# A change to a kernel

A Trainium2 kernel in raw Bass. Each change is traced through the code before it is run; then its result is given, and at the end why.

## The inputs

From the reference program:

~~~python
kernel_name = 'mk_xattn_ffn_d1_seqx_r2_c08a36'
~~~

The reference program's inputs, by name, type and shape:

~~~text
x: float32 [8, 512, 512]
ctx_1024: float32 [8, 120, 512]
mask_BxS2_ik0: int32 [8, 120]
L0_xattn_Wq: float32 [512, 512]
L0_xattn_bq: float32 [512]
L0_xattn_Wk: float32 [512, 512]
L0_xattn_bk: float32 [512]
L0_xattn_Wv: float32 [512, 512]
L0_xattn_bv: float32 [512]
L0_xattn_Wo: float32 [512, 512]
L0_xattn_bo: float32 [512]
L0_ffn_w_gate: float32 [2048, 512]
L0_ffn_w_up: float32 [2048, 512]
L0_ffn_w_down: float32 [512, 2048]
~~~

## The kernel

This version passes the check below. Parts that the changes do not touch are left out, as marked.

~~~python
from contextlib import ExitStack
import numpy as np
import concourse.bass as bass
from concourse import mybir
F32 = mybir.dt.float32
F32R = mybir.dt.float32r
F16 = mybir.dt.float16
BF16 = mybir.dt.bfloat16
I32 = mybir.dt.int32
ALU = mybir.AluOpType
ACT = mybir.ActivationFunctionType
AX_X = mybir.AxisListType.X
P = 128
B, S, D = 8, 512, 512
SK = 120
H, DH = 16, 32
F = 2048
KC = D // P
TT = S // P
HG = 4
G = H // HG
NS = B * G
FU = F // 512
UNITS = 3 * FU
CHUNKS = 2 * UNITS
CW = KC * 512 // 2
NEG = -2.0**66
LN_EPS = 1e-5
Q_EPS = 1e-5
ROUND = 1.5 * 2.0**23
HALF = 1536.0
MAGIC = ROUND + 0x6600
X1W = D + 1
assert G == TT and HG * DH == P
class Lin:
    def __init__(self, c, a=0, reg=None):
        self.c, self.a, self.reg = c, a, reg
    def __add__(self, n):
        return Lin(self.c + n, self.a, self.reg)
    def __sub__(self, n):
        return self + -n
    def __mul__(self, n):
        return Lin(self.c * n, self.a * n, self.reg)
    def __floordiv__(self, n):
        assert self.a % n == 0
        return Lin(self.c // n, self.a // n, self.reg)
    def __gt__(self, n):
        return bool(self.a) or self.c > n
    @property
    def even_odd(self):
        assert self.a % 2 == 0
        return self.c % 2
    @property
    def value(self):
        return self.reg * self.a + self.c if self.a else self.c
def count(n):
    if isinstance(n, Lin):
        assert n.c > 0, n.c
        return n.value
    return n
def held(eng, n):
    n = count(n)
    return n if isinstance(n, int) else eng.to_reg(n)
# ... lines 64 to 71 left out
def unit_place(u):
    return (8, 10, 4, 6, 9, 11, 5, 7, 0, 1, 2, 3)[u]
def build(nc, x, ctx_t, mask_row, wq, wk, wv, wo, bq, bk, bv, bo, w_all, out):
    with ExitStack() as stack:
        base = (nc.sbuf_base + 31) // 32 * 32
        arena_bytes = 205 * 1024
        stack.enter_context(nc.sbuf_tensor("arena", [P, arena_bytes], mybir.dt.uint8))
        cursor = [base]
        def place(name, shape, dt, at=None):
            size = int(np.prod(shape[1:])) * (2 if dt in (F16, BF16) else 4)
            if at is None:
                at = cursor[0]
                cursor[0] += (size + 31) // 32 * 32
                assert cursor[0] <= base + arena_bytes, name
            t = nc.alloc_sbuf_tensor_at(name, list(shape), dt, offset=at)
            return t, at + (size + 31) // 32 * 32
        def sb(name, shape, dt=F32):
            return place(name, shape, dt)[0]
# ... lines 90 to 96 left out
        assert cursor[0] - region_w == UNITS * 4096
        w_tern, _ = place("w_tern", [P, UNITS, KC, 512], BF16, region_w)
        region_t = cursor[0]
        xn_hi.append(sb("xn_hi1", [P, KC, S], F32R))
        xn_lo.append(sb("xn_lo1", [P, KC, S], F32R))
        hid_t, at = place("hid_t", [P, 2, F // P, P], BF16, region_t)
        gate, at = place("gate", [P, 2, 512], F32, at)
        y_out, at = place("y_out", [P, 2, D], F32, at)
        assert at <= cursor[0]
        wo_sb = sb("wo_sb", [P, KC, D])
        x_in = sb("x_in", [P, 4, D])
        x_res = sb("x_res", [P, 4, D])
        q_hi = sb("q_hi", [P, S], F32R)
        q_lo = sb("q_lo", [P, S], F32R)
        k_hi = sb("k_hi", [P, 4, P], F32R)
        k_lo = sb("k_lo", [P, 4, P], F32R)
        v_sb = sb("v_sb", [P, 4, P])
        ctx_sb = sb("ctx_sb", [P, 2, KC, SK])
        probs = sb("probs", [P, HG, S])
        rden16 = sb("rden16", [P, 16])
        rden = sb("rden", [P, S])
        att_t = sb("att_t", [P, 2, G, S])
        wq_sb = att_t[:, 1]
        x1 = sb("x1", [P, 4, X1W])
        xq = sb("xq", [P, 2, D], BF16)
        z = sb("z", [P, 4, D])
        part = sb("part", [P, HG * 16])
        m_neg = sb("m_neg", [P, 32])
        mm = sb("mm", [P, 32], F32R)
        spread = sb("spread", [P, 16, 32], F32R)
        pick = sb("pick", [P, HG, P], F32R)
        ones_row = sb("ones_row", [P, S], F32R)
        mask_rows = sb("mask_rows", [P, B, P], F32R)
        region_h = cursor[0]
        w_raw = sb("w_raw", [P, 2, CW])
        w_t = sb("w_t", [P, 2, CW], BF16)
        sb("region_h_rest", [P, CW])
        w_abs, at = place("w_abs", [P, 4, CW], F32, region_h)
        assert at <= cursor[0]
        hid, at = place("hid", [P, 2, F], F32, region_h)
        assert at <= cursor[0]
        xq_b = sb("xq_b", [P, 4, KC, P], BF16)
        region_b = cursor[0]
        x1_b = sb("x1_b", [P, 4, X1W])
        neg_in, at = place("neg_in", [P, B, SK], I32, region_b)
        assert at <= cursor[0]
        ident = sb("ident", [P, P])
        ident16 = sb("ident16", [P, P], F16)
        ones = sb("ones", [P, P])
        near = sb("near", [P, 16])
        head_a = sb("head_a", [P, HG])
        head_b = sb("head_b", [P, HG])
        consts = sb("consts", [P, 6])
        bq_sb = sb("bq_sb", [P, G])
# ... lines 151 to 174 left out
        bank = [stack.enter_context(nc.psum_tensor(f"bank{i}", [P, 512], F32)) for i in range(8)]
        SC, PJ, OX, PV, DEN = bank[0:4], bank[4], bank[5], bank[6], bank[7]
        GB, UB, HB, YB = bank[0:2], bank[2:4], bank[4:6], bank[6:8]
        x1_d = nc.dram_tensor("x1_d", [NS, P, X1W], F32)
        xq_d = nc.dram_tensor("xq_d", [NS, P, D], BF16)
        w_d = nc.dram_tensor("w_d", [UNITS, P, KC * 512], BF16)
        def sem(name):
            return stack.enter_context(nc.semaphore(name))
        mask_in, bias_in, bvo_in = sem("mask_in"), sem("bias_in"), sem("bvo_in")
        wq_in, wk_in, wv_in, wo_in = sem("wq_in"), sem("wk_in"), sem("wv_in"), sem("wo_in")
# ... lines 185 to 192 left out
        w_tern_in = [sem(f"w_tern_in{u}") for u in range(UNITS)]
        xq_b_in = [sem(f"xq_b_in{k}") for k in range(4)]
        x1_b_in = [sem(f"x1_b_in{k}") for k in range(4)]
        y_stored = [sem(f"y_stored{k}") for k in range(2)]
        xt_done, q_proj, kv_proj = sem("xt_done"), sem("q_proj"), sem("kv_proj")
        scores, max_turned, max_taken = sem("scores"), sem("max_turned"), sem("max_taken")
        pv_done, o_proj, xq_turned, w_sum = sem("pv_done"), sem("o_proj"), sem("xq_turned"), sem("w_sum")
        gu_done, hid_turned, y_done = sem("gu_done"), sem("hid_turned"), sem("y_done")
        wq_hi_out, xn_hi_out, q_hi_out, k_hi_out = sem("wq_hi_out"), sem("xn_hi_out"), sem("q_hi_out"), sem("k_hi_out")
        probs_out, z_out, zr_out, xq_out = sem("probs_out"), sem("z_out"), sem("zr_out"), sem("xq_out")
        w_round, w_t_out, w_abs_act = sem("w_round"), sem("w_t_out"), sem("w_abs_act")
        gate_out, hid_rounded, hid_t_out = sem("gate_out"), sem("hid_rounded"), sem("hid_t_out")
        ln1_step, xn_first = sem("ln1_step"), sem("xn_first")
        wq_lo_out, xn_lo_out, q_lo_out, k_lo_out = sem("wq_lo_out"), sem("xn_lo_out"), sem("q_lo_out"), sem("k_lo_out")
        v_out, part_out, m_out, m_hi_out, m_lo_out = (
            sem("v_out"), sem("part_out"), sem("m_out"), sem("m_hi_out"), sem("m_lo_out"))
        den_step, att_out, x1_out, ln2_step, z_step = (
            sem("den_step"), sem("att_out"), sem("x1_out"), sem("ln2_step"), sem("z_step"))
        w_abs_dve, setup_dve, pick_out, w_step = sem("w_abs_dve"), sem("setup_dve"), sem("pick_out"), sem("w_step")
        hid_out, hid_max, h_step, y_out_s = sem("hid_out"), sem("hid_max"), sem("h_step"), sem("y_out_s")
        setup_pool, rstd1_step, xn_out = sem("setup_pool"), sem("rstd1_step"), sem("xn_out")
        spread_out, res_out, rstd2_step, s_gu_out = (
            sem("spread_out"), sem("res_out"), sem("rstd2_step"), sem("s_gu_out"))
        IDENT_DONE, POOL_SETUP = 10, 32
        block = stack.enter_context(nc.Block())
        @block.sync
        def _(sp):
            x_tiles = x.rearrange("b (j p) d -> (b j) p d", p=P)
            out_tiles = out.rearrange("b (j p) d -> (b j) p d", p=P)
            def load_x(n):
                if n >= 4:
                    sp.wait_ge(xt_done, n - 3)
                sp.dma_start(x_in[:, n % 4, :], x_tiles[n]).then_inc(x_loaded[n % 4], 16)
            def load_ctx(b):
                if b >= 2:
                    sp.wait_ge(kv_proj, (b - 1) * G)
                sp.dma_start(ctx_sb[:, b % 2], ctx_t[b]).then_inc(ctx_loaded[b % 2], 16)
            def load_res(t):
                if t >= 4:
                    sp.wait_ge(x1_out, t - 3)
                sp.dma_start(x_res[:, t % 4, :], x_tiles[t]).then_inc(res_loaded[t % 4], 16)
            def load_abs(n):
                if n >= 4:
                    sp.wait_ge(w_abs_act if n % 2 else w_abs_dve, (n - 4) // 2 + 1)
                sp.dma_start(w_abs[:, n % 4, :], w_all[n]).then_inc(w_abs_in[n % 4], 16)
# ... lines 238 to 245 left out
            def store_tern(n):
                two = n % 2
                sp.wait_ge(w_t_out, n + 1)
                sp.dma_start(w_d[n // 2, :, CW * two:CW * two + CW], w_t[:, two, :]).then_inc(w_stored[two], 16)
            def load_tern(u):
                for k in range(2):
                    sp.wait_ge(w_stored[k], 16 * (u + 1))
                sp.dma_start(w_tern[:, unit_place(u)], w_d[u].rearrange("p (c n) -> p c n", c=KC))\
                    .then_inc(w_tern_in[u], 16)
            def store_x1(t):
                sp.wait_ge(z_step, t * 3 + 2)
                sp.dma_start(x1_d[t], x1[:, t % 4, :]).then_inc(x1_stored[t % 4], 16)
            def store_xq(t):
                sp.wait_ge(xq_out, t + 1)
                sp.dma_start(xq_d[t], xq[:, t % 2, :]).then_inc(xq_stored[t % 2], 16)
            def load_tile(t, four):
                sp.dma_start(xq_b[:, four], xq_d[t.value].rearrange("p (c n) -> p c n", c=KC))\
                    .then_inc(xq_b_in[four], 16)
                sp.dma_start(x1_b[:, four, :], x1_d[t.value]).then_inc(x1_b_in[four], 16)
            def store_y(t, two):
                done = held(sp, t + 1)
                sp.wait_ge(y_out_s, 1)
                sp.wait_ge(y_out_s, done)
                sp.dma_start(out_tiles[t.value], y_out[:, two, :]).then_inc(y_stored[two], 16)
            for n in range(4):
                load_x(n)
            load_ctx(0)
            sp.dma_start(wk_sb[:], wk.rearrange("(c p) n -> p c n", p=P)).then_inc(wk_in, 16)
            load_x(4)
            load_x(5)
            sp.dma_start(wo_sb[:], wo.rearrange("(c p) n -> p c n", p=P)).then_inc(wo_in, 16)
            load_x(6)
            load_ctx(1)
            for n in range(4):
                load_abs(n)
            load_x(7)
            def slot(s):
                if s >= 6:
                    store_x1(s - 6)
                if s >= 7:
                    store_xq(s - 7)
                if s + 8 < NS:
                    load_x(s + 8)
                if 3 <= s < NS:
                    load_res(s - 3)
                if s >= 30:
                    load_res(s - 1)
                if s % G == 0 and 2 <= s // G + 1 < B:
                    load_ctx(s // G + 1)
                if 4 * s + 4 < CHUNKS:
                    for n in range(4 * s + 4, 4 * s + 8):
                        load_abs(n)
                if 0 <= s - 7 < CHUNKS:
                    load_raw(s - 7)
                if 0 <= s - 9 < CHUNKS:
                    store_tern(s - 9)
                if s == 27:
                    sp.wait_ge(q_proj, NS - G)
                    for u in (0, FU, 1, FU + 1):
                        load_tern(u)
                if s == 30:
                    sp.wait_ge(kv_proj, NS)
                    for u in (2, FU + 2, 3, FU + 3):
                        load_tern(u)
                if s == 31:
                    for k in range(4):
                        sp.wait_ge(x1_stored[k], 16)
                    for k in range(2):
                        sp.wait_ge(xq_stored[k], 32)
                    for k in range(4):
                        load_tile(Lin(k), k)
                    sp.wait_ge(q_proj, NS)
                    for u in (2 * FU, 2 * FU + 1):
                        load_tern(u)
            for s in range(NS):
# ... lines 321 to 348 left out
        def _(pool):
            def rstd1_of(n):
                c = slice(n % 4, n % 4 + 1)
                pool.wait_ge(ln1_step, n * 2 + 2)
                nc.gpsimd.tensor_tensor(ve1[:, c], mv1[:, n % 4, 1:2], consts[:, 4:5], ALU.add).then_inc(rstd1_step, 1)
                pool.wait_ge(rstd1_step, n * 2 + 1)
                nc.gpsimd.tensor_tensor(rstd1[:, c], ve1[:, c], consts[:, 0:1], ALU.pow).then_inc(rstd1_step, 1)
            def norm1_apply(n):
                c = n % 4
                pool.wait_ge(rstd1_step, n * 2 + 2)
                nc.gpsimd.tensor_scalar(x_in[:, c, :], x_in[:, c, :], mv1[:, c, 0:1], rstd1[:, c:c + 1],
                                        ALU.subtract, ALU.mult).then_inc(xn_out, 1)
            def residual(t):
                four = t % 4
                if t == 0:
                    pool.wait_ge(bvo_in, 32)
                pool.wait_ge(res_loaded[four], (t // 4) * 16 + 16)
                nc.gpsimd.tensor_tensor(x_res[:, four, :], x_res[:, four, :], bo_sb[:], ALU.add).then_inc(res_out, 1)
            def spread_max(s):
                pool.wait_ge(m_hi_out, s + 1)
                pool.wait_ge(m_lo_out, s + 1)
                if s > 0:
                    pool.wait_ge(max_taken, s * HG)
                nc.gpsimd.tensor_tensor(spread[:], mm[:].unsqueeze(1).broadcast_to([P, 16, 32]),
                                        near[:].unsqueeze(2).broadcast_to([P, 16, 32]), ALU.mult).then_inc(spread_out, 1)
            def rstd2_of(t):
                c = slice(t % 4, t % 4 + 1)
                pool.wait_ge(ln2_step, t * 2 + 2)
                if t >= 4:
                    pool.wait_ge(z_out, t - 3)
                nc.gpsimd.tensor_tensor(ve2[:, c], mv2[:, t % 4, 1:2], consts[:, 4:5], ALU.add).then_inc(rstd2_step, 1)
                pool.wait_ge(rstd2_step, t * 3 + 1)
                nc.gpsimd.tensor_tensor(rstd2[:, c], ve2[:, c], consts[:, 0:1], ALU.pow).then_inc(rstd2_step, 1)
                pool.wait_ge(rstd2_step, t * 3 + 2)
                nc.gpsimd.tensor_scalar(nmr2[:, c], mv2[:, t % 4, 0:1], rstd2[:, c], -1.0, ALU.mult, ALU.mult)\
                    .then_inc(rstd2_step, 1)
            nc.gpsimd.memset(ident[:], 0.0).then_inc(setup_pool, 1)
            nc.gpsimd.memset(ones[:], 1.0).then_inc(setup_pool, 1)
            for k, value in ((0, -0.5), (1, -HALF), (2, -ROUND), (3, MAGIC), (4, LN_EPS), (5, ROUND)):
                nc.gpsimd.memset(consts[:, k:k + 1], value).then_inc(setup_pool, 1)
# ... lines 389 to 404 left out
            for k in range(8):
                pool.wait_ge(setup_pool, done + k)
                nc.gpsimd.affine_select(out=near[:], in_=near[:], compare_op=ALU.not_equal, fill=1.0, base=-16 * k,
                                        pattern=[[-1, 16]], channel_multiplier=1).then_inc(setup_pool, 1)
            done += 8
            for half, head in ((0, head_a), (64, head_b)):
                pool.wait_ge(setup_pool, done)
                nc.gpsimd.affine_select(out=head[:], in_=head[:], compare_op=ALU.is_ge, fill=0.0, base=-half,
                                        pattern=[[-16, HG]], channel_multiplier=1).then_inc(setup_pool, 1)
                pool.wait_ge(setup_pool, done + 1)
                nc.gpsimd.affine_select(out=head[:], in_=head[:], compare_op=ALU.is_ge, fill=0.0, base=half + 15,
                                        pattern=[[16, HG]], channel_multiplier=-1).then_inc(setup_pool, 1)
                done += 2
            pool.wait_ge(setup_pool, done)
            nc.gpsimd.tensor_tensor(head_a[:], head_a[:], head_b[:], ALU.add).then_inc(setup_pool, 1)
            pool.wait_ge(bias_in, 32)
            nc.gpsimd.tensor_scalar(bq_sb[:], bq_sb[:], DH ** -0.5, 0.0, ALU.mult, ALU.add).then_inc(setup_pool, 1)
            assert done + 2 == POOL_SETUP
            for n in (4, 5, 6):
                rstd1_of(n)
                norm1_apply(n)
            def slot(s):
                if s >= 4:
                    residual(s - 4)
                spread_max(s)
                if 5 <= s < 31:
                    rstd2_of(s - 5)
                if s >= 30:
                    rstd2_of(s - 4)
                if s == 31:
                    residual(s - 3)
                if s + 7 < NS:
                    rstd1_of(s + 7)
                    norm1_apply(s + 7)
            for s in range(NS):
                slot(s)
            def steps_of(t, four):
                pool.wait_ge(x1_b_in[four], count(((t - four) // 4) * 16 + 16))
                if (t - 4) * 5 + 5 > 0:
                    pool.wait_ge(h_step, count((t - 4) * 5 + 5))
                nc.gpsimd.tensor_tensor(s_gu[:, four, :], x1_b[:, four, D:X1W].broadcast_to([P, 2]),
                                        w_mean[:, 0:2], ALU.mult).then_inc(s_gu_out, 1)
            steps_of(Lin(0), 0)
            residual(29)
            residual(30)
            residual(31)
            steps_of(Lin(1), 1)
            for t in range(28, NS):
                rstd2_of(t)
            def step(t):
                if t.a or t.c < NS - 2:
                    steps_of(t + 2, (t.c + 2) % 4)
            over_tiles(pool, step)
        @block.tensor
        def _(pe):
            def turn_x(n, where):
# ... lines 461 to 464 left out
                for c in range(KC):
                    mm_ = nc.tensor.transpose(where[:, c * P:(c + 1) * P], x_in[:, n % 4, c * P:(c + 1) * P], ident[:])
                mm_.then_inc(xt_done, 1)
            def project_kv(s, where):
                b, m = s // G, s % G
# ... lines 470 to 477 left out
            def project_q(s, where):
                b, m = s // G, s % G
                pe.wait_ge(xn_lo_out, b * TT + TT)
                for k, (w_part, x_part) in enumerate(((wq_hi, xn_hi), (wq_lo, xn_hi), (wq_hi, xn_lo))):
                    for c in range(KC):
                        mm_ = nc.tensor.matmul(where[:], w_part[:, c, m * P:(m + 1) * P], x_part[b % 2][:, c, :],
                                               start=(k == 0 and c == 0), stop=(k == 2 and c == KC - 1))
                mm_.then_inc(q_proj, 1)
            def head_scores(s):
# ... lines 487 to 496 left out
                for hl in range(HG):
                    row = slice(hl * DH, hl * DH + 1)
                    mm_ = nc.tensor.matmul(SC[hl][:], mask_rows[row, b, :], ones_row[row, :], start=False, stop=True,
                                           tile_position=(hl * DH, 0))
                mm_.then_inc(scores, 1)
            def turn_max(s):
                pe.wait_ge(part_out, s * HG + HG)
                if s >= 7:
                    pe.wait_ge(xq_out, s - 6)
                nc.tensor.transpose(DEN[0:HG * 16, 0:P], part[:], ident[:]).then_inc(max_turned, 1)
            def take_max(s):
                pe.wait_ge(spread_out, s + 1)
                for hl in range(HG):
                    nc.tensor.matmul(SC[hl][:], pick[:, hl, :], spread[:].rearrange("p j t -> p (j t)"),
                                     start=False, stop=True, skip_group_check=True).then_inc(max_taken, 1)
            def value_product(s):
                four = s % 4
                pe.wait_ge(v_out, s + 1)
                pe.wait_ge(probs_out, s * HG + HG)
                if s > 0:
                    pe.wait_ge(att_out, s)
                for hl in range(HG):
                    nc.tensor.matmul(PV[hl * DH:(hl + 1) * DH, :], v_sb[0:SK, four, hl * DH:(hl + 1) * DH],
                                     probs[0:SK, hl, :], start=True, stop=True, tile_position=(0, hl * DH))
                if s + 1 < NS:
                    pe.wait_ge(m_out, s + 2)
                else:
                    pe.wait_ge(xq_out, s - 5)
                for hl in range(HG):
                    mm_ = nc.tensor.matmul(DEN[hl * DH:(hl + 1) * DH, :], ones[0:SK, 0:DH],
                                           probs[0:SK, hl, :], start=True, stop=True, tile_position=(0, hl * DH))
                mm_.then_inc(pv_done, 1)
            def turn_xq(t, where=DEN):
                pe.wait_ge(zr_out, t + 1)
                halves = z[:, t % 4, :].bitcast(F16)
                for c in range(KC):
                    mm_ = nc.tensor.transpose(where[:, c * 64:(c + 1) * 64].bitcast(F16),
                                              halves[:, 2 * c * P:2 * (c + 1) * P:2], ident16[:])
                mm_.then_inc(xq_turned, 1)
            def project_o(t, where):
                b, j = t // TT, t % TT
                if t == 0:
                    pe.wait_ge(wo_in, 16)
                pe.wait_ge(att_out, b * G + G)
                for m in range(G):
                    mm_ = nc.tensor.matmul(where[:], att_t[:, b % 2, m, j * P:(j + 1) * P], wo_sb[:, m, :],
                                           start=(m == 0), stop=(m == G - 1))
                mm_.then_inc(o_proj, 1)
            pe.wait_ge(setup_pool, IDENT_DONE)
            for n in range(4):
                turn_x(n, SC[n])
            pe.wait_ge(wk_in, 16)
            pe.wait_ge(wv_in, 16)
            project_kv(0, OX)
            turn_x(4, PJ)
            project_kv(1, PV)
            pe.wait_ge(wq_hi_out, 1)
            pe.wait_ge(wq_lo_out, 1)
            project_q(0, DEN)
            pe.wait_ge(setup_pool, POOL_SETUP)
            pe.wait_ge(setup_dve, 1)
            pe.wait_ge(pick_out, 1)
            def slot(s):
                head_scores(s)
                if s == 7:
                    pe.wait_ge(w_abs_dve, CHUNKS // 2)
                    pe.wait_ge(w_abs_act, CHUNKS // 2)
                    nc.tensor.matmul(PJ[:, 0:CHUNKS], ones[:], w_sums[:], start=True, stop=True).then_inc(w_sum, 1)
                    pe.wait_ge(w_step, 1)
                if s + 5 < NS:
                    if s == 0:
                        pe.wait_ge(xn_lo_out, 5)
                    turn_x(s + 5, PJ)
                if s + 2 < NS:
                    if s >= 5:
                        pe.wait_ge(x1_out, s - 4)
                    else:
                        pe.wait_ge(v_out, s + 1)
                    project_kv(s + 2, OX)
                if s >= 30:
                    pe.wait_ge(x1_out, s - 4)
                    project_o(s - 4, OX)
                turn_max(s)
                if s > 0:
                    value_product(s - 1)
                else:
                    pe.wait_ge(v_out, 2)
                if s + 1 < NS:
                    if s + 5 < NS:
                        pe.wait_ge(xn_lo_out, s + 6)
                    project_q(s + 1, PJ)
                take_max(s)
                if s >= 6:
                    pe.wait_ge(den_step, (s - 1) * 3 + 1)
                    turn_xq(s - 6)
                if 4 <= s < 30:
                    pe.wait_ge(v_out, s + 3)
                    project_o(s - 4, OX)
            for s in range(NS):
                slot(s)
            def gate_up(t, u, four, pair=None):
                gates, ups = pair or (GB[u % 2], UB[u % 2])
                if u == 0:
                    pe.wait_ge(xq_b_in[four], count(((t - four) // 4) * 16 + 16))
                if t * FU + u - 2 > 0:
                    pe.wait_ge(gate_out, count(t * FU + u - 1))
                if t * FU + u - 2 > 0:
                    pe.wait_ge(hid_out, count(t * FU + u - 1))
                if not t.a and t.c == 0:
                    pe.wait_ge(w_tern_in[u], 16)
                    pe.wait_ge(w_tern_in[FU + u], 16)
                for c in range(KC):
                    nc.tensor.matmul(gates[:], xq_b[:, four, c, :], w_tern[:, unit_place(u), c, :],
                                     start=(c == 0), stop=(c == KC - 1))
                    mm_ = nc.tensor.matmul(ups[:], xq_b[:, four, c, :], w_tern[:, unit_place(FU + u), c, :],
                                           start=(c == 0), stop=(c == KC - 1))
                mm_.then_inc(gu_done, 1)
            def turn_hid(t, half, two):
# ... lines 615 to 618 left out
                for k in range(8):
                    f = 8 * half + k
                    mm_ = nc.tensor.transpose(HB[half][:, k * 64:(k + 1) * 64].bitcast(F16),
                                              halves[:, 2 * f * P:2 * (f + 1) * P:2], ident16[:])
                mm_.then_inc(hid_turned, 1)
            def down(t, two):
                pe.wait_ge(hid_t_out, count(t * 2 + 2))
                if t - 1 > 0:
                    pe.wait_ge(y_out_s, count(t - 1))
                for f in range(F // P):
                    if not t.a and t.c == 0 and f % KC == 0:
                        pe.wait_ge(w_tern_in[2 * FU + f // KC], 16)
                    mm_ = nc.tensor.matmul(YB[two][:], hid_t[:, two, f, :],
                                           w_tern[:, unit_place(2 * FU + f // KC), f % KC, :],
                                           start=(f == 0), stop=(f == F // P - 1))
                mm_.then_inc(y_done, 1)
            pe.wait_ge(q_lo_out, NS)
            pe.wait_ge(x1_out, 28)
            gate_up(Lin(0), 0, 0, (PJ, OX))
            value_product(NS - 1)
            gate_up(Lin(0), 1, 0)
            gate_up(Lin(0), 2, 0)
            pe.wait_ge(den_step, (NS - 1) * 3 + 1)
            turn_xq(26)
            pe.wait_ge(gate_out, 1)
            project_o(28, PJ)
            pe.wait_ge(hid_out, 1)
            project_o(29, OX)
            gate_up(Lin(0), 3, 0)
            pe.wait_ge(x1_out, 29)
            project_o(30, PJ)
            pe.wait_ge(xq_out, 27)
            turn_xq(27)
            pe.wait_ge(x1_out, 30)
            project_o(31, OX)
            def step(t):
# ... lines 655 to 657 left out
                for u in range(FU):
                    if more:
                        gate_up(t + 1, u, nxt)
                    if u in (1, 2):
                        if peeled == 0:
                            pe.wait_ge(x1_out, 30 + u)
                        turn_hid(t, u - 1, t.c % 2)
                    if peeled == 0 and u != 2:
                        pe.wait_ge(xq_out, 28 + (u + 1) // 2)
                        turn_xq(28 + (u + 1) // 2)
                if peeled == 0:
                    pe.wait_ge(att_out, NS)
                if peeled == 1:
                    pe.wait_ge(xq_out, NS)
                down(t, t.c % 2)
                if peeled == 0:
                    pe.wait_ge(xq_out, 31)
                    turn_xq(31)
            over_tiles(pe, step)
        @block.scalar
        def _(act):
            def sum_abs(n):
                act.wait_ge(w_abs_in[n % 4], (n // 4) * 16 + 16)
                nc.scalar.activation(w_abs[:, n % 4, :], w_abs[:, n % 4, :], ACT.Abs,
                                     accum_out=w_sums[:, n:n + 1]).then_inc(w_abs_act, 1)
            def turned_x(n, where):
                b, j = n // TT, n % TT
                act.wait_ge(xt_done, n + 1)
                if b >= 2:
                    act.wait_ge(q_proj, (b - 1) * G)
                nc.scalar.activation(xn_hi[b % 2][:, :, j * P:(j + 1) * P],
                                     where[:].rearrange("p (c t) -> p c t", c=KC), ACT.Identity).then_inc(xn_hi_out, 1)
            def projected_k(s, where):
                act.wait_ge(kv_proj, s + 1)
                if s >= 4:
                    act.wait_ge(scores, s - 3)
                nc.scalar.activation(k_hi[:, s % 4, 0:SK], where[:, 0:SK], ACT.Identity, bias=bk_sb[:, s % G:s % G + 1])\
                    .then_inc(k_hi_out, 1)
            def projected_q(s, where):
                act.wait_ge(q_proj, s + 1)
                if s > 0:
                    act.wait_ge(scores, s)
                nc.scalar.activation(q_hi[:], where[:], ACT.Identity, bias=bq_sb[:, s % G:s % G + 1])\
                    .then_inc(q_hi_out, 1)
            def exponentials(s):
                for hl in range(HG):
                    act.wait_ge(max_taken, s * HG + hl + 1)
                    if hl == 0 and s > 0:
                        act.wait_ge(pv_done, s)
                    nc.scalar.activation(probs[:, hl, :], SC[hl][:], ACT.Exp).then_inc(probs_out, 1)
            def normalised(t):
                four = t % 4
                act.wait_ge(rstd2_step, t * 3 + 3)
                if t >= 4:
                    act.wait_ge(xq_turned, t - 3)
                nc.scalar.activation(z[:, four, :], x1[:, four, 0:D], ACT.Identity, scale=rstd2[:, four:four + 1],
                                     bias=nmr2[:, four:four + 1]).then_inc(z_out, 1)
            def rounded(t):
                four = t % 4
                act.wait_ge(z_step, t * 3 + 3)
                nc.scalar.activation(z[:, four, :], z[:, four, :], ACT.Identity, scale=rq[:, four:four + 1],
                                     bias=consts[:, 3:4]).then_inc(zr_out, 1)
            def turned_xq(t, where=DEN):
                act.wait_ge(xq_turned, t + 1)
                if t >= 2:
                    act.wait_ge(xq_stored[t % 2], (t // 2) * 16)
                nc.scalar.activation(xq[:, t % 2, :], where[:, 0:256].bitcast(F16), ACT.Identity,
                                     bias=consts[:, 1:2]).then_inc(xq_out, 1)
            def ternary(n):
# ... lines 727 to 736 left out
                nc.scalar.activation(w_t[:, two, :], w_raw[:, two, :], ACT.Sign, bias=consts[:, 2:3])\
                    .then_inc(w_t_out, 1)
            nc.scalar.dma_start(wq_sb, wq.rearrange("(c p) n -> p c n", p=P)).then_inc(wq_in, 16)
            nc.scalar.dma_start(bq_sb[:], bq).then_inc(bias_in, 16)
            nc.scalar.dma_start(bk_sb[:], bk).then_inc(bias_in, 16)
            nc.scalar.dma_start(neg_in[:].rearrange("p b n -> p (b n)"), mask_row.broadcast_to([P, B * SK]))\
                .then_inc(mask_in, 16)
            nc.scalar.dma_start(wv_sb[:], wv.rearrange("(c p) n -> p c n", p=P)).then_inc(wv_in, 16)
            nc.scalar.dma_start(bv_sb[0:SK, :], bv.unsqueeze(0).broadcast_to([SK, D])).then_inc(bvo_in, 16)
            nc.scalar.dma_start(bo_sb[:], bo.unsqueeze(0).broadcast_to([P, D])).then_inc(bvo_in, 16)
            act.wait_ge(wq_in, 16)
            nc.scalar.activation(wq_hi[:], wq_sb, ACT.Identity, scale=DH ** -0.5).then_inc(wq_hi_out, 1)
            for n in range(4):
                turned_x(n, SC[n])
            act.wait_ge(setup_pool, POOL_SETUP)
            projected_k(0, OX)
            turned_x(4, PJ)
            projected_k(1, PV)
            projected_q(0, DEN)
            def slot(s):
                if s + 5 < NS:
                    turned_x(s + 5, PJ)
                if s + 2 < NS:
                    projected_k(s + 2, OX)
                if 4 * s < CHUNKS:
                    sum_abs(4 * s + 1)
                    sum_abs(4 * s + 3)
                if 0 <= s - 8 < CHUNKS:
                    ternary(s - 8)
                if s == 31:
                    rounded(s - 6)
                if s >= 5:
                    normalised(s - 5)
                if s + 1 < NS:
                    projected_q(s + 1, PJ)
                exponentials(s)
                if 6 <= s < 31:
                    turned_xq(s - 6)
                if 5 <= s < 30:
                    rounded(s - 5)
            def silu(t, u, four, where=None):
                act.wait_ge(gu_done, count(t * FU + u + 1))
                if u == 0:
                    act.wait_ge(s_gu_out, count(t + 1))
                if t * FU + u - 1 > 0:
                    act.wait_ge(hid_out, count(t * FU + u - 1))
                nc.scalar.activation(gate[:, u % 2, :], (where or GB[u % 2])[:], ACT.Silu, scale=s_gu[:, four, 0:1])\
                    .then_inc(gate_out, 1)
            def round_hid(t, two):
                act.wait_ge(h_step, count(t * 5 + 4))
                for half in range(2):
                    cols = slice(half * (F // 2), (half + 1) * (F // 2))
                    nc.scalar.activation(hid[:, two, cols], hid[:, two, cols], ACT.Identity,
                                         scale=hq[:, two:two + 1], bias=consts[:, 3:4]).then_inc(hid_rounded, 1)
            def turned_hid(t, half, two):
                act.wait_ge(hid_turned, count(t * 2 + half + 1))
                if t - 1 > 0:
                    act.wait_ge(y_done, count(t - 1))
                nc.scalar.activation(hid_t[:, two, 8 * half:8 * half + 8, :].rearrange("p f n -> p (f n)"),
                                     HB[half][:].bitcast(F16), ACT.Identity, bias=consts[:, 1:2]).then_inc(hid_t_out, 1)
            for s in range(NS):
                slot(s)
            silu(Lin(0), 0, 0, PJ)
            turned_xq(25)
            normalised(27)
            rounded(26)
            silu(Lin(0), 1, 0)
            silu(Lin(0), 2, 0)
            rounded(27)
            turned_xq(26)
            normalised(28)
            silu(Lin(0), 3, 0)
            normalised(29)
            rounded(28)
            turned_xq(27)
            def step(t):
# ... lines 813 to 843 left out
        def _(dve):
# ... lines 845 to 852 left out
            def norm1_apply(n):
                c = n % 4
                dve.wait_ge(rstd1_step, n * 2 + 2)
                nc.vector.tensor_scalar(x_in[:, c, :], x_in[:, c, :], mv1[:, c, 0:1], rstd1[:, c:c + 1],
                                        ALU.subtract, ALU.mult).then_inc(xn_first, 1)
            def split_x(n, where):
                b, j = n // TT, n % TT
                cols = slice(j * P, (j + 1) * P)
                dve.wait_ge(xn_hi_out, n + 1)
                nc.vector.tensor_tensor(xn_lo[b % 2][:, :, cols], where[:].rearrange("p (c t) -> p c t", c=KC),
                                        xn_hi[b % 2][:, :, cols].bitcast(F32), ALU.subtract).then_inc(xn_lo_out, 1)
            def split_q(s, where):
                dve.wait_ge(q_hi_out, s + 1)
                nc.vector.scalar_tensor_tensor(out=q_lo[:], in0=where[:], scalar=bq_sb[:, s % G:s % G + 1],
                                               in1=q_hi[:].bitcast(F32), op0=ALU.add, op1=ALU.subtract)\
                    .then_inc(q_lo_out, 1)
            def split_k(s, where):
                dve.wait_ge(k_hi_out, s + 1)
                nc.vector.scalar_tensor_tensor(out=k_lo[:, s % 4, 0:SK], in0=where[:, 0:SK],
                                               scalar=bk_sb[:, s % G:s % G + 1],
                                               in1=k_hi[:, s % 4, 0:SK].bitcast(F32), op0=ALU.add, op1=ALU.subtract)\
                    .then_inc(k_lo_out, 1)
            def value_bias(s, where):
                m = s % G
                if s >= 4:
                    dve.wait_ge(pv_done, s - 3)
                nc.vector.tensor_tensor(v_sb[0:SK, s % 4, :], where[0:SK, 256:256 + P],
                                        bv_sb[0:SK, m * P:(m + 1) * P], ALU.add).then_inc(v_out, 1)
# ... lines 881 to 888 left out
            def split_max(s):
# ... lines 890 to 892 left out
                                        AX_X, ALU.max).then_inc(m_out, 1)
                dve.wait_ge(m_out, s + 1)
                if s > 0:
                    dve.wait_ge(spread_out, s)
                nc.vector.tensor_copy(mm[0:rows, :], m_neg[0:rows, :]).then_inc(m_hi_out, 1)
                dve.wait_ge(m_hi_out, s + 1)
                nc.vector.tensor_tensor(mm[rows:2 * rows, :], m_neg[0:rows, :], mm[0:rows, :].bitcast(F32),
                                        ALU.subtract).then_inc(m_lo_out, 1)
            def attention_out(s):
                b, m = s // G, s % G
                dve.wait_ge(pv_done, s + 1)
                nc.vector.tensor_reduce(rden16[:], DEN[:].rearrange("p (j r) -> p j r", r=32), AX_X, ALU.max,
                                        apply_transpose=True).then_inc(den_step, 1)
                dve.wait_ge(den_step, s * 3 + 1)
                nc.vector.reciprocal(rden16[:], rden16[:]).then_inc(den_step, 1)
                dve.wait_ge(den_step, s * 3 + 2)
                nc.vector.transpose(rden[:].rearrange("p (j r) -> p j r", r=32),
                                    rden16[:].unsqueeze(2).broadcast_to([P, 16, 32])).then_inc(den_step, 1)
                dve.wait_ge(den_step, s * 3 + 3)
                if b >= 2:
                    dve.wait_ge(o_proj, (b - 1) * G)
                nc.vector.tensor_tensor(att_t[:, b % 2, m, :], PV[:], rden[:], ALU.mult).then_inc(att_out, 1)
            def first_sum(t, where):
                four = t % 4
                dve.wait_ge(o_proj, t + 1)
                dve.wait_ge(res_out, t + 1)
                if t >= 4:
                    dve.wait_ge(x1_stored[four], (t // 4) * 16)
                nc.vector.tensor_tensor(x1[:, four, 0:D], where[:], x_res[:, four, :], ALU.add).then_inc(x1_out, 1)
            def norm2(t):
                four = t % 4
                dve.wait_ge(x1_out, t + 1)
                if t >= 4:
                    dve.wait_ge(rstd2_step, (t - 4) * 3 + 3)
                nc.vector.bn_stats(stat2[:, four, :], x1[:, four, 0:D]).then_inc(ln2_step, 1)
                dve.wait_ge(ln2_step, t * 2 + 1)
                nc.vector.bn_aggr(mv2[:, four, :], stat2[:, four, :]).then_inc(ln2_step, 1)
            def step_of(t):
                four = t % 4
# ... lines 932 to 939 left out
            def sum_abs(n):
                dve.wait_ge(w_abs_in[n % 4], (n // 4) * 16 + 16)
                nc.vector.tensor_reduce(w_sums[:, n:n + 1], w_abs[:, n % 4, :], AX_X, ALU.add,
                                        apply_absolute_value=True).then_inc(w_abs_dve, 1)
# ... lines 944 to 967 left out
            def slot(s):
                if 5 <= s < 31:
                    first_sum(s - 5, OX)
                maxima(s)
                if s == 7:
                    dve.wait_ge(w_sum, 1)
                    nc.vector.tensor_reduce(w_mean[:], PJ[:, 0:CHUNKS].rearrange("p (w n) -> p w n", w=3),
                                            AX_X, ALU.add).then_inc(w_step, 1)
                    dve.wait_ge(w_step, 1)
                    nc.vector.tensor_scalar(w_mean[:], w_mean[:], 1.0 / (F * D), Q_EPS, ALU.mult, ALU.max)\
                        .then_inc(w_step, 1)
                    dve.wait_ge(w_step, 2)
                    nc.vector.reciprocal(w_scale[:], w_mean[:]).then_inc(w_step, 1)
                split_max(s)
                if s + 5 < NS:
                    split_x(s + 5, PJ)
                if s + 2 < NS:
                    split_k(s + 2, OX)
                    value_bias(s + 2, OX)
                if 5 <= s < 31:
                    norm2(s - 5)
                if s >= 30:
                    first_sum(s - 4, OX)
                if s > 0:
                    attention_out(s - 1)
                if s >= 30:
                    norm2(s - 4)
                if s + 1 < NS:
                    split_q(s + 1, PJ)
                if s + 7 < NS:
                    norm1(s + 7)
                if s >= 5:
                    step_of(s - 5)
                if 4 * s < CHUNKS:
                    sum_abs(4 * s)
                    sum_abs(4 * s + 2)
# ... lines 1004 to 1064 left out
_ARRAYS = ("x", "ctx_t", "mask_row", "wq", "wk", "wv", "wo", "bq", "bk", "bv", "bo", "w_all")
def kernel(**inputs):
# ... lines 1067 to 1084 left out
    args = [nc.dram_tensor(f"in_{k}", arrays[k].shape, mybir.dt.from_np(arrays[k].dtype), kind="ExternalInput").ap()
            for k in _ARRAYS]
    args.append(nc.dram_tensor("out_y", (B, S, D), F32, kind="ExternalOutput").ap())
# ... lines 1088 to 1091 left out
~~~

## The check

Each version is built for the chip and then run in the instruction-level simulator with its race detector on. The run must end, and the outputs must be finite and agree with the reference within bounds. A version can fail by a data race, a semaphore race, a deadlock, NaN or inf, wrong values, a read of memory that it has not written, or a refusal by the build. The simulator fills memory that was never written with NaN and refuses most reads of bytes that still belong to an earlier tile. The race detector takes semaphore waits and drains, with what follows from them, as order. Queue order serves between TensorE's matmuls and transposes, except in the row-tile case below; on another engine it does not order a compute instruction's write after an earlier compute instruction's read, whatever the distance. It also counts as data races, when nothing orders them, two engines on one PSUM bank and 32-partition quadrant, reads included; two matmuls from different row tiles of one tiling mode into one bank and quadrant; and two Pool instructions in which different Q7 cores both read or both write the same 16 partitions, the cores being counted from each operand's start partition. A wait on an engine's compute instruction covers its earlier compute instructions. Most reads of SBUF or PSUM bytes last written under another tensor's name are refused, padding included.

## Change 1, to the kernel above

~~~diff
--- before.py
+++ after.py
@@ -103,11 +103,19 @@
         gate, at = place("gate", [P, 2, 512], F32, at)
         y_out, at = place("y_out", [P, 2, D], F32, at)
         assert at <= cursor[0]
-        wo_sb = sb("wo_sb", [P, KC, D])
+        wo_hi = sb("wo_hi", [P, KC, D], F32R)
+        wo_lo = sb("wo_lo", [P, KC, D], F32R)
+        region_b = cursor[0]
         x_in = sb("x_in", [P, 4, D])
+        spare = sb("spare", [P, 8])
+        x1_b, at = place("x1_b", [P, 4, X1W], F32, region_b)
+        assert at <= cursor[0]
         x_res = sb("x_res", [P, 4, D])
+        region_q = cursor[0]
         q_hi = sb("q_hi", [P, S], F32R)
         q_lo = sb("q_lo", [P, S], F32R)
+        xq_b, at = place("xq_b", [P, 4, KC, P], BF16, region_q)
+        assert at <= cursor[0]
         k_hi = sb("k_hi", [P, 4, P], F32R)
         k_lo = sb("k_lo", [P, 4, P], F32R)
         v_sb = sb("v_sb", [P, 4, P])
@@ -115,8 +123,13 @@
         probs = sb("probs", [P, HG, S])
         rden16 = sb("rden16", [P, 16])
         rden = sb("rden", [P, S])
-        att_t = sb("att_t", [P, 2, G, S])
-        wq_sb = att_t[:, 1]
+        region_a = cursor[0]
+        att_hi = sb("att_hi", [P, 2, G, S], F32R)
+        neg_in, _ = place("neg_in", [P, B, SK], I32, region_a)
+        att_lo = sb("att_lo", [P, 2, G, S], F32R)
+        wq_raw, _ = place("wq_raw", [P, KC, D], F32, region_a + 4 * G * S)
+        wo_raw, _ = place("wo_raw", [P, KC, D], F32, region_a + 3 * 4 * G * S)
+        wq_sb, wo_sb = wq_raw[:], wo_raw[:]
         x1 = sb("x1", [P, 4, X1W])
         xq = sb("xq", [P, 2, D], BF16)
         z = sb("z", [P, 4, D])
@@ -134,11 +147,6 @@
         w_abs, at = place("w_abs", [P, 4, CW], F32, region_h)
         assert at <= cursor[0]
         hid, at = place("hid", [P, 2, F], F32, region_h)
-        assert at <= cursor[0]
-        xq_b = sb("xq_b", [P, 4, KC, P], BF16)
-        region_b = cursor[0]
-        x1_b = sb("x1_b", [P, 4, X1W])
-        neg_in, at = place("neg_in", [P, B, SK], I32, region_b)
         assert at <= cursor[0]
         ident = sb("ident", [P, P])
         ident16 = sb("ident16", [P, P], F16)
@@ -199,6 +207,7 @@
         pv_done, o_proj, xq_turned, w_sum = sem("pv_done"), sem("o_proj"), sem("xq_turned"), sem("w_sum")
         gu_done, hid_turned, y_done = sem("gu_done"), sem("hid_turned"), sem("y_done")
         wq_hi_out, xn_hi_out, q_hi_out, k_hi_out = sem("wq_hi_out"), sem("xn_hi_out"), sem("q_hi_out"), sem("k_hi_out")
+        wo_hi_out, att_hi_out = sem("wo_hi_out"), sem("att_hi_out")
         probs_out, z_out, zr_out, xq_out = sem("probs_out"), sem("z_out"), sem("zr_out"), sem("xq_out")
         w_round, w_t_out, w_abs_act = sem("w_round"), sem("w_t_out"), sem("w_abs_act")
         gate_out, hid_rounded, hid_t_out = sem("gate_out"), sem("hid_rounded"), sem("hid_t_out")
@@ -206,11 +215,12 @@
         wq_lo_out, xn_lo_out, q_lo_out, k_lo_out = sem("wq_lo_out"), sem("xn_lo_out"), sem("q_lo_out"), sem("k_lo_out")
         v_out, part_out, m_out, m_hi_out, m_lo_out = (
             sem("v_out"), sem("part_out"), sem("m_out"), sem("m_hi_out"), sem("m_lo_out"))
-        den_step, att_out, x1_out, ln2_step, z_step = (
-            sem("den_step"), sem("att_out"), sem("x1_out"), sem("ln2_step"), sem("z_step"))
+        den_step, x1_out, ln2_step, z_step = (
+            sem("den_step"), sem("x1_out"), sem("ln2_step"), sem("z_step"))
         w_abs_dve, setup_dve, pick_out, w_step = sem("w_abs_dve"), sem("setup_dve"), sem("pick_out"), sem("w_step")
         hid_out, hid_max, h_step, y_out_s = sem("hid_out"), sem("hid_max"), sem("h_step"), sem("y_out_s")
         setup_pool, rstd1_step, xn_out = sem("setup_pool"), sem("rstd1_step"), sem("xn_out")
+        wo_lo_out, att_lo_out = sem("wo_lo_out"), sem("att_lo_out")
         spread_out, res_out, rstd2_step, s_gu_out = (
             sem("spread_out"), sem("res_out"), sem("rstd2_step"), sem("s_gu_out"))
         IDENT_DONE, POOL_SETUP = 10, 32
@@ -273,7 +283,7 @@
             sp.dma_start(wk_sb[:], wk.rearrange("(c p) n -> p c n", p=P)).then_inc(wk_in, 16)
             load_x(4)
             load_x(5)
-            sp.dma_start(wo_sb[:], wo.rearrange("(c p) n -> p c n", p=P)).then_inc(wo_in, 16)
+            sp.dma_start(wo_sb, wo.rearrange("(c p) n -> p c n", p=P)).then_inc(wo_in, 16)
             load_x(6)
             load_ctx(1)
             for n in range(4):
@@ -308,6 +318,7 @@
                     for u in (2, FU + 2, 3, FU + 3):
                         load_tern(u)
                 if s == 31:
+                    sp.wait_ge(scores, NS)
                     for k in range(4):
                         sp.wait_ge(x1_stored[k], 16)
                     for k in range(2):
@@ -364,6 +375,13 @@
                     pool.wait_ge(bvo_in, 32)
                 pool.wait_ge(res_loaded[four], (t // 4) * 16 + 16)
                 nc.gpsimd.tensor_tensor(x_res[:, four, :], x_res[:, four, :], bo_sb[:], ALU.add).then_inc(res_out, 1)
+            def split_att(s):
+                b, m = s // G, s % G
+                pool.wait_ge(att_hi_out, s + 1)
+                if b >= 2:
+                    pool.wait_ge(o_proj, (b - 1) * G)
+                nc.gpsimd.tensor_tensor(att_lo[:, b % 2, m, :], rden[:], att_hi[:, b % 2, m, :].bitcast(F32),
+                                        ALU.subtract).then_inc(att_lo_out, 1)
             def spread_max(s):
                 pool.wait_ge(m_hi_out, s + 1)
                 pool.wait_ge(m_lo_out, s + 1)
@@ -423,6 +441,8 @@
             for n in (4, 5, 6):
                 rstd1_of(n)
                 norm1_apply(n)
+            pool.wait_ge(wo_hi_out, 1)
+            nc.gpsimd.tensor_tensor(wo_lo[:], wo_sb, wo_hi[:].bitcast(F32), ALU.subtract).then_inc(wo_lo_out, 1)
             def slot(s):
                 if s >= 4:
                     residual(s - 4)
@@ -433,6 +453,8 @@
                     rstd2_of(s - 4)
                 if s == 31:
                     residual(s - 3)
+                if s > 0:
+                    split_att(s - 1)
                 if s + 7 < NS:
                     rstd1_of(s + 7)
                     norm1_apply(s + 7)
@@ -444,6 +466,7 @@
                     pool.wait_ge(h_step, count((t - 4) * 5 + 5))
                 nc.gpsimd.tensor_tensor(s_gu[:, four, :], x1_b[:, four, D:X1W].broadcast_to([P, 2]),
                                         w_mean[:, 0:2], ALU.mult).then_inc(s_gu_out, 1)
+            split_att(NS - 1)
             steps_of(Lin(0), 0)
             residual(29)
             residual(30)
@@ -514,7 +537,7 @@
                 pe.wait_ge(v_out, s + 1)
                 pe.wait_ge(probs_out, s * HG + HG)
                 if s > 0:
-                    pe.wait_ge(att_out, s)
+                    pe.wait_ge(den_step, s * 4)
                 for hl in range(HG):
                     nc.tensor.matmul(PV[hl * DH:(hl + 1) * DH, :], v_sb[0:SK, four, hl * DH:(hl + 1) * DH],
                                      probs[0:SK, hl, :], start=True, stop=True, tile_position=(0, hl * DH))
@@ -536,11 +559,13 @@
             def project_o(t, where):
                 b, j = t // TT, t % TT
                 if t == 0:
-                    pe.wait_ge(wo_in, 16)
-                pe.wait_ge(att_out, b * G + G)
-                for m in range(G):
-                    mm_ = nc.tensor.matmul(where[:], att_t[:, b % 2, m, j * P:(j + 1) * P], wo_sb[:, m, :],
-                                           start=(m == 0), stop=(m == G - 1))
+                    pe.wait_ge(wo_lo_out, 1)
+                pe.wait_ge(att_lo_out, b * G + G)
+                parts = ((att_hi, wo_hi), (att_hi, wo_lo), (att_lo, wo_hi))
+                for k, (a_part, w_part) in enumerate(parts):
+                    for m in range(G):
+                        mm_ = nc.tensor.matmul(where[:], a_part[:, b % 2, m, j * P:(j + 1) * P], w_part[:, m, :],
+                                               start=(k == 0 and m == 0), stop=(k == 2 and m == G - 1))
                 mm_.then_inc(o_proj, 1)
             pe.wait_ge(setup_pool, IDENT_DONE)
             for n in range(4):
@@ -587,7 +612,7 @@
                     project_q(s + 1, PJ)
                 take_max(s)
                 if s >= 6:
-                    pe.wait_ge(den_step, (s - 1) * 3 + 1)
+                    pe.wait_ge(den_step, (s - 1) * 4 + 1)
                     turn_xq(s - 6)
                 if 4 <= s < 30:
                     pe.wait_ge(v_out, s + 3)
@@ -638,7 +663,7 @@
             value_product(NS - 1)
             gate_up(Lin(0), 1, 0)
             gate_up(Lin(0), 2, 0)
-            pe.wait_ge(den_step, (NS - 1) * 3 + 1)
+            pe.wait_ge(den_step, (NS - 1) * 4 + 1)
             turn_xq(26)
             pe.wait_ge(gate_out, 1)
             project_o(28, PJ)
@@ -666,7 +691,7 @@
                         pe.wait_ge(xq_out, 28 + (u + 1) // 2)
                         turn_xq(28 + (u + 1) // 2)
                 if peeled == 0:
-                    pe.wait_ge(att_out, NS)
+                    pe.wait_ge(den_step, NS * 4)
                 if peeled == 1:
                     pe.wait_ge(xq_out, NS)
                 down(t, t.c % 2)
@@ -699,6 +724,15 @@
                     act.wait_ge(scores, s)
                 nc.scalar.activation(q_hi[:], where[:], ACT.Identity, bias=bq_sb[:, s % G:s % G + 1])\
                     .then_inc(q_hi_out, 1)
+            def split_att(s):
+                b, m = s // G, s % G
+                act.wait_ge(den_step, s * 4 + 4)
+                if s == G:
+                    act.wait_ge(wq_lo_out, 1)
+                    act.wait_ge(wo_lo_out, 1)
+                if b >= 2:
+                    act.wait_ge(o_proj, (b - 1) * G)
+                nc.scalar.activation(att_hi[:, b % 2, m, :], rden[:], ACT.Identity).then_inc(att_hi_out, 1)
             def exponentials(s):
                 for hl in range(HG):
                     act.wait_ge(max_taken, s * HG + hl + 1)
@@ -753,6 +787,8 @@
             turned_x(4, PJ)
             projected_k(1, PV)
             projected_q(0, DEN)
+            act.wait_ge(wo_in, 16)
+            nc.scalar.activation(wo_hi[:], wo_sb, ACT.Identity).then_inc(wo_hi_out, 1)
             def slot(s):
                 if s + 5 < NS:
                     turned_x(s + 5, PJ)
@@ -767,6 +803,8 @@
                     rounded(s - 6)
                 if s >= 5:
                     normalised(s - 5)
+                if s > 0:
+                    split_att(s - 1)
                 if s + 1 < NS:
                     projected_q(s + 1, PJ)
                 exponentials(s)
@@ -800,6 +838,7 @@
             turned_xq(25)
             normalised(27)
             rounded(26)
+            split_att(NS - 1)
             silu(Lin(0), 1, 0)
             silu(Lin(0), 2, 0)
             rounded(27)
@@ -899,19 +938,18 @@
                 nc.vector.tensor_tensor(mm[rows:2 * rows, :], m_neg[0:rows, :], mm[0:rows, :].bitcast(F32),
                                         ALU.subtract).then_inc(m_lo_out, 1)
             def attention_out(s):
-                b, m = s // G, s % G
                 dve.wait_ge(pv_done, s + 1)
                 nc.vector.tensor_reduce(rden16[:], DEN[:].rearrange("p (j r) -> p j r", r=32), AX_X, ALU.max,
                                         apply_transpose=True).then_inc(den_step, 1)
-                dve.wait_ge(den_step, s * 3 + 1)
+                dve.wait_ge(den_step, s * 4 + 1)
                 nc.vector.reciprocal(rden16[:], rden16[:]).then_inc(den_step, 1)
-                dve.wait_ge(den_step, s * 3 + 2)
+                dve.wait_ge(den_step, s * 4 + 2)
+                if s > 0:
+                    dve.wait_ge(att_lo_out, s)
                 nc.vector.transpose(rden[:].rearrange("p (j r) -> p j r", r=32),
                                     rden16[:].unsqueeze(2).broadcast_to([P, 16, 32])).then_inc(den_step, 1)
-                dve.wait_ge(den_step, s * 3 + 3)
-                if b >= 2:
-                    dve.wait_ge(o_proj, (b - 1) * G)
-                nc.vector.tensor_tensor(att_t[:, b % 2, m, :], PV[:], rden[:], ALU.mult).then_inc(att_out, 1)
+                dve.wait_ge(den_step, s * 4 + 3)
+                nc.vector.tensor_tensor(rden[:], PV[:], rden[:], ALU.mult).then_inc(den_step, 1)
             def first_sum(t, where):
                 four = t % 4
                 dve.wait_ge(o_proj, t + 1)
~~~

### Trace

1. The hunks in order.
 - SBUF: `wo_sb` becomes `wo_hi`/`wo_lo` in F32R. `x1_b` moves over `x_in` plus `spare`, and `xq_b` over `q_hi`/`q_lo`. `att_t` becomes `att_hi`/`att_lo`. `neg_in`, `wq_raw` and `wo_raw` are laid inside these two. The old `xq_b`, `x1_b` and `neg_in` places go.
 - Semaphores: `wo_hi_out`, `att_hi_out`, `wo_lo_out` and `att_lo_out` are new; `att_out` goes; `den_step` counts 4 per head group instead of 3.
 - SP: the `wo` DMA targets `wo_raw`; slot 31 gains `sp.wait_ge(scores, NS)`.
 - Pool: `split_att`, the `wo_lo` subtraction, and calls in slots 1 to 31 and after the loop.
 - PE: `project_o` takes 12 F32R matmuls; the `den_step` waits are rescaled; two `att_out` waits become `den_step` waits.
 - ACT: `split_att`, `wo_hi`, calls in slots 1 to 31 and in the tail.
 - DVE: `attention_out` multiplies in place into `rden`, with a new wait on `att_lo_out`.

2. Does it fit? Growth is 8192 (`wo_lo`) + 32 (`spare`) + 16384 (`att_lo`) − 4096 (`xq_b`) − 8224 (`x1_b`) = 12288 bytes. The printed tensors sum after the change to about 202560 bytes: region_w 49152, xn 16384, and so on through `bq_sb`. `bv_sb` and `bo_sb` bring this to about 206656 if they are plain 2048-byte rows. The limit is 209920. The remaining small tensors are placed in left-out lines, so the total cannot be closed exactly; no printed line overruns it. The printed asserts hold: `x1_b` needs 8208, rounded to 8224, against 8192 + 32, and `xq_b` needs 4096 against 4096.

3. Overlays in `att_hi`/`att_lo`. `wq_raw` starts at region_a + 8192, which is `att_hi[:, 1]`; `wo_raw` starts at +24576, which is `att_lo[:, 1]`. Can the first write of half 1 (s = 4) overtake readers of the raw weights? ACT at `s == G` waits for `wq_lo_out` and `wo_lo_out`, and Pool's s = 4 write waits for `att_hi_out` 5, so both are ordered. `neg_in` lies in half 0, and its reader is left out. ACT's first write waits for `den_step` 4, which follows scores that used `mask_rows`; no conflict is visible.

4. `x1_b` and `xq_b` are loaded in SP slot 31. Their bytes were last used through `turn_x(31)` (PE slot 26) and `head_scores(31)`. `sp.wait_ge(scores, NS)` needs 32, one increment per `head_scores`, and PE completes its matmuls in order, as the Trainium skill's TensorE page states. That orders these loads. PE reaches `head_scores(31)` without anything SP issues after the wait, so this line makes no cycle.

5. `rden` reuse. The s = 1 transpose waits for `att_lo_out` 1; Pool's subtraction s = 0 waited for `att_hi_out` 1, and ACT's copy waited for `den_step` 4. All readers of the previous value are thus finished. `rden16` is protected by `pe.wait_ge(den_step, s * 4)` ahead of the `pv_done` that the next reduce awaits.

6. Reuse of the attention halves at s = 8 (b = 2): ACT and Pool wait for `o_proj` 4, so tiles 0 to 3 have been projected. Pool's reads of `att_hi` at s = 0 are covered through the DVE wait on `att_lo_out`. Operands: Pool touches only SBUF, and the F32R matmuls take the form that `project_q` already uses.

7. Loop progress at a middle trip, s = 10. ACT `split_att(9)` waits for `den_step` 40, from DVE `attention_out(9)` in slot 10. That needs `pv_done` 10 (PE slot 10, after ACT's slot-9 exponentials) and `att_lo_out` 9 (Pool slot 9). ACT's `normalised(5)` in front of it needs `rstd2_of(5)`, which Pool issues before its own `split_att(9)`. No cycle here. At s = 30 and 31 Pool's extra `rstd2_of(26)` and `rstd2_of(27)` wait for `norm2`, which DVE issues after `attention_out(29)` and `attention_out(30)`; of Pool's splits those need only `split_att(28)` and `split_att(29)`, from its earlier slots. The slots run through.

8. Counts after the loop. `split_att(s - 1)` ran for s = 1 to 31, so `att_hi_out` stands at 31 once ACT leaves its slots, and `att_lo_out` reaches 31 too. The pair for s = 31 is left to the tails. Are the tails in a compatible order on the two engines?

9. The Pool tail opens with `split_att(NS - 1)`, whose first instruction is `pool.wait_ge(att_hi_out, s + 1)`, a wait for 32. Only after it comes `steps_of(Lin(0), 0)`, which holds the only printed increment of `s_gu_out`.

10. The ACT tail opens with `silu(Lin(0), 0, 0, PJ)`. For u = 0 that executes `act.wait_ge(s_gu_out, count(t + 1))`, and `Lin(0) + 1` counts to 1. Then come `turned_xq(25)`, `normalised(27)`, `rounded(26)`, and only then `split_att(NS - 1)`, which makes the 32nd increment of `att_hi_out`.

11. Could either wait be met some other way? `s_gu_out` starts at 0, and no earlier `steps_of` call exists in the Pool slots. `att_hi_out` is incremented only in ACT's `split_att`, once per call. So Pool waits at 31 of 32 for ACT, while ACT waits at 0 of 1 for Pool. Each engine runs its own instruction stream in order, so neither passes its wait. Before the change Pool went straight to `steps_of(Lin(0), 0)` after its slots, and the added call closes the cycle.

12. Remaining places. PE's tail wait `den_step` (NS − 1) · 4 + 1 = 125 comes from the reduce of `attention_out(31)`, and `NS * 4` = 128 from its multiply; the numbers are consistent. `project_o(28)` needs `att_lo_out` 32 and would stall behind the same cycle. The bodies of `over_tiles`, `step`, `step_of`, `head_scores`, `maxima` and others are left out, and nothing above rests on them.

13. Weighing: the overlays and the semaphore rescaling close on printed lines, and the space sum shows no overrun. The cycle between Pool's `att_hi_out` ≥ 32 and ACT's `s_gu_out` ≥ 1 holds on every schedule. The forecast is a run that stops just after slot 31, with no output finished.

Verdict before the run: it deadlocks (chance of passing: 3 in 100).

### Result

The version deadlocked.

~~~text
DeadlockException: Deadlock detected!
simulate(): machine quiescent with 26 timeline(s) still parked — deadlock:
  Core 0: ACT waits for PL, PL waits for ACT.
  The program has branches, so an instruction said to be still to come may never run.
  Core 0: ACT is stuck at I-6153 (Activation, kernel.py:821): s_gu_out (Sem213) is 0 and must be >= 1. PL I-1444 (TensorTensor, kernel.py:467) would add 1, but comes 2 instructions a
~~~

## Trying a fix

Step 11 found it, resting on steps 9 and 10. `s_gu_out` at 0, needed at 1, is ACT's parked `silu`; PL I-1444 is the increment in `steps_of`, behind Pool's `split_att(NS - 1)`. The message is cut after the instruction distance. Pool must issue that increment first.

~~~diff
--- before.py
+++ after.py
@@ -467,6 +467,6 @@
                 nc.gpsimd.tensor_tensor(s_gu[:, four, :], x1_b[:, four, D:X1W].broadcast_to([P, 2]),
                                         w_mean[:, 0:2], ALU.mult).then_inc(s_gu_out, 1)
+            steps_of(Lin(0), 0)
             split_att(NS - 1)
-            steps_of(Lin(0), 0)
             residual(29)
             residual(30)
~~~

`steps_of(Lin(0), 0)` needs only a load that SP issues after `scores` 32, so ACT leaves `silu`. Moving ACT's split earlier instead would fail: `den_step` 128 needs `value_product(31)`, which needs `xq_out` 26 from `turned_xq(25)`. Counts and space stay unchanged. `project_o(28)` then gets `att_lo_out` 32. The main risk is the left-out DVE tail, whose `attention_out(31)` must precede any wait for ACT's second `silu`, or a race there that the deadlock hid. Chance of passing: 85 in 100.

The patched version passed the check.

The pass confirms the cycle and its cure; the patched version was not run on a chip. All of change 1 stays, and Pool's last split merely starts after `steps_of(Lin(0), 0)`.

## Why change 1 failed

The deciding rule comes from the code and the Trainium skill's architecture page: each engine has its own instruction stream and meets the others only through semaphores, so two waits never end when the increment that each needs sits behind the other one. In the passing kernel Pool had no `split_att`, so `steps_of` came directly after the slots. A chip would hang too, by the same waits (not run).

The trace in hindsight. The forecast was right, and by the real cause: steps 8 to 11 decided it, and they hold. Step 12 is too strong in saying that nothing rests on the left-out bodies: step 4's last use of `q_hi`/`q_lo` and the progress through the slots in steps 4 and 7 pass through `head_scores` and `maxima`, whose reads or waits are in left-out lines. The message, with ACT in the `silu` after its slots, bears that progress out for ACT. Step 13 likewise says that the overlays close on printed lines, against step 3's left-out reader. Recounted: the 12288 bytes of growth, the 202560 printed bytes, 125 and 128 for `den_step`, and the offsets 8192 and 24576 all hold. Step 2 rests on left-out small tensors, and step 3 on the left-out reader of `neg_in`. The patched version alters neither the layout nor the overlays, so under this check the doubts about space and `neg_in` are settled.

To carry over. When a wait is added to an engine's stream, in a loop or in a tail, follow back all that must happen before the increment it waits for, through every engine on the way. None of that may stand behind the new wait in its own stream.
